# A change to a kernel

A Trainium2 kernel in raw Bass. Each change is traced through the code before it is run; then its result is given, and at the end why.

## The inputs

From the reference program:

~~~python
kernel_name = 'mk_decoder_postln_d1_seqx_r8_22f5be'
~~~

The reference program's inputs, by name, type and shape:

~~~text
x: float32 [4, 256, 256]
ctx_1024: float32 [4, 64, 128]
L0_attn_ln_in_w: float32 [256]
L0_attn_in_proj_w: float32 [1024, 256]
L0_attn_conv_w: float32 [512, 4]
L0_attn_conv_b: float32 [512]
L0_attn_x_proj_w: float32 [160, 512]
L0_attn_dt_ln_w: float32 [128]
L0_attn_b_ln_w: float32 [16]
L0_attn_c_ln_w: float32 [16]
L0_attn_dt_proj_w: float32 [512, 128]
L0_attn_dt_proj_b: float32 [512]
L0_attn_A_log: float32 [512, 16]
L0_attn_D_param: float32 [512]
L0_attn_out_proj_w: float32 [256, 512]
L0_attn_ln_ff_w: float32 [256]
L0_attn_router_w: float32 [8, 256]
L0_attn_w1: float32 [8, 704, 256]
L0_attn_w3: float32 [8, 704, 256]
L0_attn_w2: float32 [8, 256, 704]
L0_xattn_Wq: float32 [256, 2048]
L0_xattn_Wk: float32 [128, 2048]
L0_xattn_Wv: float32 [128, 2048]
L0_xattn_Wo: float32 [2048, 256]
L0_xattn_gq: float32 [128]
L0_xattn_gk: float32 [128]
L0_ffn_w_gate: float32 [704, 256]
L0_ffn_w_up: float32 [704, 256]
L0_ffn_w_down: float32 [256, 704]
L0_ffn_up_reorder_index: int32 [256]
L0_ffn_down_reorder_index: int32 [704]
~~~

## The kernel

This version passes the check below. Parts that the changes do not touch are left out, as marked.

~~~python
from contextlib import ExitStack
import numpy as np
import concourse.bass as bass
from concourse import mybir
F32, BF16 = mybir.dt.float32, mybir.dt.bfloat16
I32, U32 = mybir.dt.int32, mybir.dt.uint32
ALU, ACT, AX = mybir.AluOpType, mybir.ActivationFunctionType, mybir.AxisListType
P = 128
BATCH, SEQ, D = 4, 256, 256
T = BATCH * SEQ
TILES = T // P
HALF_TILES = TILES // 2
KD = D // P
HALF = 512
# ... lines 15 to 18 left out
E, FF = 8, 704
FCH = -(-FF // P)
MOE_W = 3 * FCH * D
OUT_TILES = 2 * TILES + E - 1
IN_TILES = OUT_TILES + 2
PICKS = 2 * TILES
COLS = IN_TILES + IN_TILES % 2
DE = D + E
HEADS, DH, KV, CTX = 16, 128, 64, 128
PAIRS = HEADS // 2
KVT = BATCH * KV
FPAD = FCH * P
FP8_MAX = 448.0
ROUND_AT = 2.0 ** 20
LEAST_ADDED = 1.5 * 2.0 ** 14
NOT_SIGN = 0x7FFFFFFF
ARENA_KB = 181
C_BUFS = 4
ADD_TRANSPOSED = True
UNITS = 2 * NS * (CI // 2)
LANE_AT = {}
for _name, _n in LANES:
# ... lines 41 to 45 left out
def build(nc, inp, out):
    with ExitStack() as ctx:
# ... lines 48 to 52 left out
        def view(at_kb, shape, dt=F32, rows=P):
            size = int(np.prod(shape)) * (2 if dt == BF16 else 4)
            assert at_kb * 1024 + size <= ARENA_KB * 1024 and size % 4 == 0
            at = int(at_kb * 256)
            v = arena[0:rows, at:at + size // 4]
            if dt != F32:
                v = v.bitcast(dt)
            dims = ["a", "b", "c"][:len(shape)]
            if len(shape) > 1:
                v = v.rearrange(f"p ({' '.join(dims)}) -> p {' '.join(dims)}", **dict(zip(dims[1:], shape[1:])))
            return v
# ... lines 64 to 70 left out
        ident = sb("ident", [P, P])
# ... lines 72 to 74 left out
        neg_half = sb("neg_half", [P, P])
# ... lines 76 to 121 left out
        bounds = sb("bounds", [P, E + 1], I32)
# ... lines 123 to 130 left out
        bn = sb("bn", [P, TILES, 6])
        mv = sb("mv", [P, TILES, 2])
# ... lines 133 to 139 stand in the diff
        x1T, x_now, q_junk = view(147, [KD, T]), view(155, [2, KD, P]), view(157, [2, HALF])
        shift, soft, pT = view(163, [2, HEADS, KV]), view(171, [2, HEADS, KV]), view(0, [2, PAIRS, P])
        gqk = sb("gqk", [P, 1])
        k_ms = sb("k_ms", [P, 2 * HEADS])
        k_rs = sb("k_rs", [P, 2 * HEADS])
        top = sb("top", [P, 2, HEADS])
        q_ms = sb("q_ms", [P, 2, HEADS])
        q_rs = sb("q_rs", [P, 2, HEADS])
        total_e = sb("total_e", [P, 2, HEADS])
        up_row, down_row = view(96, [D]), view(97, [FF])
        up_equal, down_equal = view(104.5, [KD, D]), view(106.5, [FCH, FF])
        down_diag, up_diag = view(90, [FCH, P]), view(93, [KD, P])
        up_mask, down_mask = sb("up_mask", [P, D]), view(96, [FPAD])
        w_raw = [view(72.5, [FCH, D]), view(78.5, [FCH, D]), view(84.5, [KD, FF])]
        w_size = [view(66.5, [FCH * D]), view(66.5, [FCH * D]), view(90, [KD * FF])]
        w_fp8 = [view(34.5, [FCH, D], BF16), view(37.5, [FCH, D], BF16), view(116.5, [KD, FPAD], BF16)]
        w_fp8T = [view(73.5, [KD, FPAD], BF16), view(76.5, [KD, FPAD], BF16), view(84.5, [FCH, D], BF16)]
        diag = [view(87.5, [FCH, P]), view(66.5, [FCH, P]), view(69.5, [KD, P])]
        scale_rows = [view(56.5, [FPAD]), view(59.5, [FPAD]), view(62.5, [D])]
        x_in, x_size = view(66.5, [2, D]), view(68.5, [2, D])
        qx, qxT = view(32.5, [TILES, D], BF16), view(36.5, [KD, T], BF16)
        gate_s, up_s = view(0, [2, FF]), view(6, [2, FF])
        prod, t_in, t_size = view(12, [FF]), view(15, [FF]), view(18, [FF])
        t_fp8, t_fp8T = view(21, [FPAD], BF16), view(23, [FCH, P], BF16)
# ... lines 164 to 183 left out
        ident16 = sb("ident16", [P, P], BF16)
# ... lines 185 to 187 left out
        ps = ctx.enter_context(nc.psum_tensor("ps", [P, 8, HALF], F32))
        names = """ld_x ld_small ld_win ld_proj consts pads sumsq1 ms_ready rstd
# ... lines 190 to 192 left out
            scan_done hc_done y_summed ym_done ymT_psum ymT_done out_psum dve_chain ld_cols tables zero_set res_done sumsq3 hn_done hn_stored
            win_scaled routing routing_psum ld_out logit_sub y_free marked route_psum
# ... lines 195 to 201 stand in the diff
            tT_done y2_psum y2_read y_scaled attn_chain ff_chain bn5 eps5 rstd_out out_done stored""".split()
# ... lines 203 to 210 stand in the diff
                sp.dma_start(dst, src).then_inc(s[signal], 16)
            load(x[:, :, :], inp["x"].rearrange("b s d -> (b s) d").rearrange("(i p) d -> p i d", p=P), "ld_x")
# ... lines 213 to 225 left out
            sp.wait_ge(s["zero_set"], 1)
            load(hn_rows[0:1, :], zero[:, :], "hn_stored")
            sp.wait_ge(s["conv_out"], CI)
            load(w_out[:, :, 0:D], inp["w_out"], "ld_out")
            def load_weights(e):
                sp.dma_start(w_moe[e % 2], inp["w_moe"][e]).then_inc(s[f"ld_w{e % 2}"], 16)
# ... lines 232 to 234 left out
            sp.wait_ge(s["c_scaled"], 1)
            sp.dma_start(c_dram, c_rows).then_inc(s["c_stored"], 16)
            sp.wait_ge(s["c_stored"], 16)
            for m in range(C_BUFS):
                load_c_row(m)
            sp.wait_ge(s["dt_psum"], 2 * CI)
            sp.wait_ge(s["b_scaled"], 2)
            load_weights(0)
            sp.wait_ge(s["softplus"], CI)
            load(ctxT, inp["ctxT"], "ld_v")
            load(w_v, inp["w_v"], "ld_v")
            sp.wait_ge(s["dtxT_psum"], 2 * CI)
            load_weights(1)
            for m in range(C_BUFS, 2 * NS):
                sp.wait_ge(s["hc_done"], 2 * (m - C_BUFS) + 2)
                load_c_row(m)
            for half in range(2):
# ... lines 252 to 257 stand in the diff
            sp.wait_ge(s["routed"], 1)
            for e in range(1, E - 1):
                done = sp.value_load(bounds[0:1, e:e + 1], min_val=1, max_val=OUT_TILES)
                sp.wait_ge(s["y_ready"], done + 1)
                load_weights(e + 1)
            total = sp.value_load(bounds[0:1, E:E + 1], min_val=E, max_val=OUT_TILES)
            sp.wait_ge(s["y_stored"], total * 16)
            for half in range(2):
                for k in range(2):
                    at = 1 + k * T + half * HALF
# ... lines 268 to 270 left out
            for half in range(2):
                tiles = slice(half * TILES // 2, (half + 1) * TILES // 2)
                sp.wait_ge(s["out_done"], (half + 1) * TILES // 2)
                sp.dma_start(o[:, tiles, :], x[:, tiles, :]).then_inc(s["stored"], 16)
            sp.wait_ge(s["stored"], 32)
        @block.gpsimd
        def _(pool):
            pool.memset(ident[:, :], 0.0).then_inc(s["pads"], 1)
# ... lines 279 to 324 left out
            for unit in range(UNITS):
# ... lines 326 to 330 left out
                pool.tensor_tensor(in_chunks(hC[:, unit % 2, :]), in_chunks(h[:, unit % 2, :]),
                                   c_bc[:, m % C_BUFS, :].unsqueeze(1).to_broadcast([P, 2, HALF]), ALU.mult).then_inc(s["hc_done"], 1)
            pool.wait_ge(s["ld_idx"], 48)
            pool.wait_ge(s["da_ready"], UNITS)
            for m, name in enumerate(("w_gate", "w_up")):
                for c in range(FCH):
                    pool.indirect_dma_start(w_raw[m][:, c, :], None, inp[name], bass.IndirectOffsetOnAxis(gather_at[:, c:c + 1].bitcast(U32), 0))\
                        .then_inc(s[f"gathered_w{m}"], 16)
            for half in range(2):
                tiles = slice(half * HALF_TILES, (half + 1) * HALF_TILES)
                pool.wait_ge(s["ms_ready"], 5 + half)
                pool.tensor_tensor(rs[:, tiles], ms[:, tiles], neg_half[:, tiles], ALU.pow).then_inc(s["rstd"], 1)
            def gather_rows(index):
                pool.indirect_dma_start(row_in, None, hn_rows[:, :], bass.IndirectOffsetOnAxis(index, 0)).then_inc(s["ld_rows"], 16)
# ... lines 345 to 369 stand in the diff
            rstd("eps3", "rstd_x1", 1, slice(0, TILES))
            pool.wait_ge(s["x1T_done"], 2)
            def place_tile(i, j):
                pool.wait_ge(s["q_psum"], 4 * i + 12)
# ... lines 374 to 376 left out
                ins.then_inc(s["x_now_ready"], 1)
            def query_rstd(i, j):
                pool.wait_ge(s["q_eps"], i + 1)
                pool.sem_inc(s["waited"], 1)
                pool.tensor_tensor(q_rs[:, j, :], q_ms[:, j, :], neg_half[:, 0:HEADS], ALU.pow).then_inc(s["q_rstd"], 1)
            def tile_rstd(i, j):
                pool.wait_ge(s["eps4"], i + 1)
                pool.sem_inc(s["waited"], 1)
                pool.tensor_tensor(tile_rs[:, j:j + 1], tile_var[:, j:j + 1], neg_half[:, 0:1], ALU.pow).then_inc(s["rstd_x2"], 1)
# ... lines 386 to 408 left out
        def _(act):
# ... lines 410 to 426 left out
            for n in range(4 * CI):
                c, half = divmod(n, 2)
                act.wait_ge(s["in_psum"], n + 1)
                src = ps[:, 4 + n % 4, :]
# ... lines 431 to 465 left out
            def decay_of(unit):
# ... lines 467 to 469 left out
                for k in range(2):
                    c = 2 * pair + k
                    ins = nc.scalar.activation(dA_b[:, unit % 2, 2 * k:2 * k + 2, 1:], dt_b[:, c, 2 * half:2 * half + 2, 1:], ACT.Exp,
                                               scale=a_neg[:, c, n:n + 1])
                ins.then_inc(s["da_ready"], 1)
            def input_rows(m, tiles):
# ... lines 476 to 478 left out
                for i in tiles:
                    act.wait_ge(s["dtxT_done"], HALF_TILES * half + i + 1)
                    nc.scalar.activation(sdtx[m % 2][:, i, :], dtxT[:, HALF_TILES * half + i, :], ACT.Identity,
                                         scale=b_tok[:, HALF_TILES * half + i, n:n + 1]).then_inc(s["sdtx_ready"], 1)
# ... lines 483 to 492 left out
            for half in range(2):
                for c in range(CI):
                    act.wait_ge(s["ymT_psum"], half * CI + c + 1)
                    nc.scalar.activation(ymT[half][:, c, :], ps[:, CI * half + c, :], ACT.Identity).then_inc(s["ymT_done"], 1)
            act.wait_ge(s["dbx_ready"], UNITS)
            act.dma_start(w_o, inp["w_o"]).then_inc(s["ld_o"], 16)
            def normed(tiles, turn):
                act.wait_ge(s["rstd"], turn)
                for i in tiles:
                    nc.scalar.activation(hn[:, i, :], res[:, i, :], ACT.Identity, scale=rs[:, i:i + 1]).then_inc(s["hn_done"], 1)
            for i in range(TILES):
                act.wait_ge(s["res_done"], i + 1)
                nc.scalar.activation(hn[:, i, :], res[:, i, :], ACT.Square, accum_out=ms[:, i:i + 1]).then_inc(s["sumsq3"], 1)
                if i == HALF_TILES + 1:
                    normed(range(HALF_TILES), 3)
            step = 0
            def take_values(n):
                act.wait_ge(s["kv_psum"], n + 1)
                nc.scalar.activation(vT[:, 2 * n:2 * n + 2, :], ps[:, 2 + n % 6, :].rearrange("p (a b) -> p a b", a=2), ACT.Identity).then_inc(s["kv_out"], 1)
# ... lines 512 to 514 left out
            for n in range(2, PAIRS):
                take_values(n)
            act.wait_ge(s["logit_sub"], 1)
            nc.scalar.activation(prob[:, :, :], best[:, :, :], ACT.Exp).then_inc(s["a_exp"], 1)
            def take_values_times_output(n, bank):
# ... lines 520 to 531 stand in the diff
                with act.Fori(first, last) as j:
                    for q in range(FCH // 2):
# ... lines 534 to 562 stand in the diff
                nc.scalar.activation(qk[n % KD][:, :, 2 * pair:2 * pair + 2, :].rearrange("p b h t -> p h b t"),
                                     ps[:, 2 + step % 6, :].rearrange("p (h b t) -> p h b t", h=2, b=BATCH), ACT.Identity).then_inc(s["kv_out"], 1)
                step += 1
            act.wait_ge(s["x1T_psum"], 2)
            nc.scalar.activation(x1T[:, 1, :], ps[:, 2:4, :].rearrange("p a b -> p (a b)"), ACT.Identity).then_inc(s["x1T_done"], 1)
            def mean_squares(i, j, groups):
                for g in groups:
                    act.wait_ge(s["q_psum"], 4 * i + g + 17)
                    act.wait_ge(s["q_squared"], 4 * i + g + 1)
                    if g == 0:
                        act.wait_ge(s["q_rstd"], i + 1)
                    for hd in range(4):
                        ins = nc.scalar.activation(q_junk[:, g % 2, hd * DH:(hd + 1) * DH], ps[:, g % 2, hd * DH:(hd + 1) * DH], ACT.Square,
                                                   scale=float(DH) ** -0.5, accum_out=q_ms[:, j, 4 * g + hd:4 * g + hd + 1])
                    ins.then_inc(s["q_squared"], 1)
# ... lines 578 to 580 left out
            def take_transposed_probs(i, j):
                act.wait_ge(s["attn_psum"], i + 1)
                for half in range(2):
                    act.wait_ge(s["pT_psum"], 2 * i + half + 5)
                    nc.scalar.activation(pT[:, j, 4 * half:4 * half + 4, :], ps[:, 4 + half, :].rearrange("p (a b) -> p a b", b=P),
                                         ACT.Identity).then_inc(s["pT_done"], 1)
# ... lines 587 to 630 left out
        def _(dve):
            chain = [0]
            def link(ins):
                chain[0] += 1
                ins.then_inc(s["dve_chain"], 1)
                dve.wait_ge(s["dve_chain"], chain[0])
# ... lines 637 to 652 left out
            for c in range(CI):
                if c == CI - 1:
                    dve.wait_ge(s["indexed"], KD + FCH)
                    diagonals(up_diag, up_col[:, :], KD).then_inc(s["counted"], 1)
                    diagonals(down_diag, down_col[:, :], FCH).then_inc(s["counted"], 1)
# ... lines 658 to 663 left out
                for k in range(1, TAPS):
                    ins = nc.vector.scalar_tensor_tensor(acc, xpad[:, c, :, k:k + SEQ], tap(k), acc, ALU.mult, ALU.add)
# ... lines 666 to 668 left out
                        ins.then_inc(s["conv_acc"], 1)
            dve.wait_ge(s["spread_psum"], 2)
# ... lines 671 to 694 stand in the diff
                    dve.sem_inc(s["quantised"], 1)
            quantise(2)
# ... lines 697 to 700 left out
            for g, (at, width) in enumerate(groups):
                dst = ms[:, (g + 1) * TILES:(g + 2) * TILES]
                link(nc.vector.tensor_reduce(dst, sq[:, :, at:at + width], axis=AX.X, op=ALU.add))
                nc.vector.tensor_scalar(dst, dst, 1.0 / width, 1e-6, ALU.mult, ALU.add).then_inc(s["ms_ready"], 1)
            link(nc.vector.tensor_tensor(x_rms[:, :], ms[:, 0:TILES], rs[:, 0:TILES], ALU.mult))
            dve.wait_ge(s["routing_psum"], 1)
            nc.vector.tensor_tensor(x_logit[:, :, :], ps[:, 4, 0:TILES * E].rearrange("p (i e) -> p i e", e=E),
                                    x_rms[:, :].unsqueeze(2).to_broadcast([P, TILES, E]), ALU.mult).then_inc(s["routing"], 1)
# ... lines 709 to 739 left out
            def scan_of(unit):
# ... lines 741 to 745 left out
                nc.vector.tensor_tensor_scan(h[:, k, :], dA[:, k, :], ps[:, 2 * k:2 * k + 2, :].rearrange("p a b -> p (a b)"), 0.0,
                                             ALU.mult, ALU.add).then_inc(s["scan_done"], 1)
# ... lines 748 to 757 left out
            def mean_square(tiles):
                dve.wait_ge(s["sumsq3"], tiles.stop)
                nc.vector.tensor_scalar(ms[:, tiles], ms[:, tiles], 1.0 / D, 1e-6, ALU.mult, ALU.add).then_inc(s["ms_ready"], 1)
            for i in range(TILES):
                dve.wait_ge(s["out_psum"], i + 1)
                nc.vector.tensor_tensor(res[:, i, :], x[:, i, :], ps[:, i, 0:D], ALU.add).then_inc(s["res_done"], 1)
                link(nc.vector.tensor_tensor(logit[:, i, :], x_logit[:, i, :], ps[:, i, D:DE], ALU.add))
                link(nc.vector.max(best[:, i, :], logit[:, i, :]))
# ... lines 766 to 771 stand in the diff
            for k in range(2):
                ins = nc.vector.tensor_tensor(picked[:, k, :, :], iota_e[:, :].unsqueeze(1).to_broadcast([P, TILES, E]),
                                              best_f[:, :, k:k + 1].to_broadcast([P, TILES, E]), ALU.is_equal)
            link(ins)
            link(nc.vector.tensor_tensor(both[:, :, :].rearrange("p e i -> p i e"), picked[:, 0, :, :], picked[:, 1, :, :], ALU.add))
            flat = lambda t: t[:, :, :].rearrange("p e i -> p (e i)")
            nc.vector.tensor_tensor_scan(flat(up_to), flat(same_e), flat(both), 0.0, ALU.mult, ALU.add).then_inc(s["marked"], 1)
            mean_square(slice(HALF_TILES, TILES))
            dve.wait_ge(s["route_psum"], 1)
            link(nc.vector.tensor_scalar(count_i[:, :], ps[:, 0, 0:E], float(P - 1), None, ALU.add))
# ... lines 782 to 801 left out
            nc.vector.tensor_scalar(bounds[:, 1:E + 1], count[:, 1, :], 1.0 / P, None, ALU.mult).then_inc(s["routed"], 1)
            dve.wait_ge(s["route_psum"], 3)
            index = lambda g: ps[:, 0, g * COLS:(g + 1) * COLS]
            link(nc.vector.tensor_copy(pos_of[:, :], index(0)))
            nc.vector.scalar_tensor_tensor(row_of[:, :], index(1), float(P), pos_of[:, :], ALU.mult, ALU.add).then_inc(s["routed"], 1)
            dve.wait_ge(s["routed"], 2)
            nc.vector.scalar_tensor_tensor(result_of[:, :], index(2), float(T), row_of[:, :], ALU.mult, ALU.add).then_inc(s["routed"], 1)
# ... lines 809 to 812 left out
            nc.vector.tensor_tensor(best[:, :, :], best[:, :, :], rs[:, 0:TILES].unsqueeze(2).to_broadcast([P, TILES, 8]), ALU.mult).then_inc(s["logit_sub"], 1)
# ... lines 814 to 817 left out
            dve.sem_inc(s["xT_psum"], 1)
# ... lines 819 to 822 left out
            def take_transposed(tile):
                dve.wait_ge(s["xT_psum"], tile + 2)
                nc.vector.tensor_tensor(xT, ps[:, 7, 0:D].rearrange("p (k n) -> p k n", k=KD),
                                        cols[:, 3:5].unsqueeze(2).to_broadcast([P, KD, P]), ALU.mult).then_inc(s["xT_done"], 1)
# ... lines 827 to 833 stand in the diff
                        three = slice(3 * half, 3 * half + 3)
# ... lines 835 to 840 stand in the diff
            link(nc.vector.reciprocal(stat[:, 2, :], stat[:, 1, :]))
            link(nc.vector.tensor_tensor(prob[:, :, :], prob[:, :, :], stat_of(2), ALU.mult))
            last = 0
# ... lines 844 to 853 stand in the diff
                        dve.wait_ge(s["gate_act"], j * (FCH // 2) + q + 1)
# ... lines 855 to 859 left out
                    dve.wait_ge(s["y_free"], j + 1)
                    nc.vector.tensor_copy(y_row, ps[:, 6, 0:D]).then_inc(s["y_ready"], 1)
# ... lines 862 to 881 stand in the diff
                for k in range(2):
                    for n, i in enumerate(tiles):
                        if k:
                            dve.wait_ge(s["x1_sum"], half * TILES + n + 1)
                        nc.vector.scalar_tensor_tensor(x[:, i, :], y_got[k][:, i, :], prob[:, i, k:k + 1], x[:, i, :], ALU.mult, ALU.add).then_inc(s["x1_sum"], 1)
# ... lines 887 to 889 left out
            def variances(stats, eps, tiles):
# ... lines 891 to 894 left out
                nc.vector.tensor_scalar(ms[:, tiles], mv[:, tiles, 1:2].rearrange("p a b -> p (a b)"), 1e-5, None, ALU.add).then_inc(s[eps], 1)
# ... lines 896 to 904 left out
            dve.wait_ge(s["x1T_psum"], 1)
            nc.vector.tensor_copy(x1T[:, 0, :], ps[:, 0:2, :].rearrange("p a b -> p (a b)")).then_inc(s["x1T_done"], 1)
# ... lines 907 to 915 left out
                nc.vector.tensor_tensor(shift[:, j, :, :], scores, over(top, j), ALU.subtract).then_inc(s["s_taken"], 1)
            def add_epsilon(i, j):
                dve.wait_ge(s["q_squared"], 4 * i + 6)
                nc.vector.tensor_scalar(q_ms[:, j, :], q_ms[:, j, :], 1e-5, None, ALU.add).then_inc(s["q_eps"], 1)
# ... lines 920 to 1048 left out
        def _(pe):
# ... lines 1050 to 1072 left out
            def spread_diagonals(diagonals, chunks, bank):
                for at in range(0, chunks, 4):
                    n = min(4, chunks - at)
                    ins = nc.tensor.matmul(ps[:, bank + at // 4, 0:n * P], ones[:, :], diagonals[:, at:at + n, :].rearrange("p a b -> p (a b)"), start=True, stop=True)
                ins.then_inc(s["spread_psum"], 1)
# ... lines 1078 to 1149 left out
            def sum_states(unit):
                pair = unit % 2
                pe.wait_ge(s["hc_done"], unit + 1)
                for k in range(2):
                    for i in range(HALF_TILES):
                        at = k * HALF + i * P
# ... lines 1156 to 1189 left out
            kv = [0]
            def kv_bank():
                if kv[0] >= 6:
                    pe.wait_ge(s["kv_out"], kv[0] - 5)
                kv[0] += 1
                return 2 + (kv[0] - 1) % 6
            def values(n):
                bank = kv_bank()
# ... lines 1198 to 1200 left out
            def values_times_output(n, bank):
                for b in range(2 * (n % 2), 2 * (n % 2) + 2):
                    for hd in range(2):
                        ins = nc.tensor.matmul(ps[hd * KV:(hd + 1) * KV, bank, (b % 2) * D:(b % 2 + 1) * D], vT[:, 2 * (n // 2) + hd, b * KV:(b + 1) * KV],
                                               w_o[:, 2 * (n // 2) + hd, :], start=True, stop=True)
                ins.then_inc(s["kv_psum"], 1)
# ... lines 1207 to 1219 left out
            width = 2 * COLS
            for n in range(PICKS):
                pe.wait_ge(s["marked"], n + 2)
                nc.tensor.matmul(ps[:, 0, 0:width], at_pos[:, n, :], at_tile[:, n, 0:2, :].rearrange("p g m -> p (g m)"),
                                 start=(n == 0), stop=(n == PICKS - 1))
            for n in range(TILES, PICKS):
                ins = nc.tensor.matmul(ps[:, 0, width:width + COLS], at_pos[:, n, :], at_tile[:, n, 2, :],
                                       start=(n == TILES), stop=(n == PICKS - 1))
            ins.then_inc(s["route_psum"], 1)
            def transpose_fp8(turn, m):
                pe.wait_ge(s["quantised"], (2, 3, 1)[m])
                pe.wait_ge(s["tables"], 12)
# ... lines 1232 to 1238 stand in the diff
            def transpose_rows(tile):
                pe.wait_ge(s["ld_rows"], 16 * tile + 16)
                pe.wait_ge(s["xT_done"], tile + 1)
# ... lines 1242 to 1260 stand in the diff
                pe.wait_ge(s[f"ld_w{e % 2}"], 16 * (e // 2 + 1))
                with pe.Fori(first, last) as j:
                    pe.wait_ge(s["xT_done"], j + 2)
                    for q in range(FCH // 2):
                        pe.wait_ge(s["hid_done"], j * (FCH // 2) + q + 1 + q // 2)
                        for w, bank in ((w1, 2 * q), (w3, 2 * q + 1)):
                            for c in range(2):
                                for k in range(KD):
                                    at = (2 * q + c) * P
                                    ins = nc.tensor.matmul(ps[:, bank, c * P:(c + 1) * P], w[:, k, at:at + P], xT[:, k, :],
# ... lines 1271 to 1276 left out
                            pe.wait_ge(s["hid_done"], (j + 1) * (FCH // 2) + c // 2 + 1)
                        ins = nc.tensor.matmul(ps[:, 6, 0:D], hid[:, c, :], w2[:, c, :], start=(c == 0), stop=(c == FCH - 1))
# ... lines 1279 to 1310 stand in the diff
                pair, k = divmod(n, KD)
                pe.wait_ge(s["kv_out"], 3 * PAIRS + 9 + pair)
                for hd in range(2):
                    ins = nc.tensor.matmul(ps[:, bank, hd * KVT:(hd + 1) * KVT], w_qT[:, 2 * pair + hd, k * P:(k + 1) * P], kT[:, 2 * pair + hd, :],
                                           start=True, stop=True)
                ins.then_inc(s["kv_psum"], 1)
            pe.wait_ge(s["kv_out"], kv[0])
            for i in range(TILES):
                pe.wait_ge(s["x1_done"], i + 1)
                for k in range(KD):
                    ins = nc.tensor.transpose(ps[:, 2 * k + i // 4, (i % 4) * P:(i % 4 + 1) * P], x[:, i, k * P:(k + 1) * P], ident[:, :])
                    if i == TILES - 1:
                        ins.then_inc(s["x1T_psum"], 1)
            pe.wait_ge(s["x1T_done"], 2)
            pe.wait_ge(s["ld_q"], 16)
            def scores_of(i, j, b):
                pe.wait_ge(s["x_now_ready"], i + 1)
                pe.wait_ge(s["s_taken"], i + 1)
# ... lines 1329 to 1333 left out
                ins.then_inc(s["s_psum"], 1)
# ... lines 1335 to 1341 left out
            def transpose_probs(i, j):
                pe.wait_ge(s["s_soft"], i + 3)
                for half in range(2):
                    pe.wait_ge(s["pT_done"], 2 * i + half + 1)
                    for n in range(4):
                        at = 8 * half + 2 * n
# ... lines 1348 to 1413 left out
def kernel(**inputs):
# ... lines 1415 to 1424 left out
    def index(v):
        return v.view(np.int32)[::2] if v.dtype.itemsize == 8 else v.view(np.int32)
    w_moe = np.zeros((E, P, MOE_W), np.float32)
    for e in range(E):
        for k, name in enumerate(("w1", "w3")):
            at = k * KD * FPAD
# ... lines 1431 to 1457 left out
~~~

## The check

Each version is built for the chip and then run in the instruction-level simulator with its race detector on. The run must end, and the outputs must be finite and agree with the reference within bounds. A version can fail by a data race, a semaphore race, a deadlock, NaN or inf, wrong values, a read of memory that it has not written, or a refusal by the build. The simulator fills memory that was never written with NaN and refuses most reads of bytes that still belong to an earlier tile.

## Change 1, to the kernel above

~~~diff
--- before.py
+++ after.py
@@ -133,7 +133,7 @@
         ctxT = view(127.5, [KVT])
         vw = view(90.5, [PAIRS, BATCH, D])
         w_v, vT, w_o = view(119.5, [HEADS * DH]), view(131, [HEADS, KVT]), view(147, [HEADS, D])
-        w_k, k_raw, k_sq = view(40.5, [HEADS * DH]), view(131, [2, HEADS * DH]), view(147, [2, HEADS * DH])
+        w_k, k_raw, k_sq = view(40.5, [HEADS * DH]), view(131, [2, HEADS * DH]), view(48.5, [2, 2, HALF])
         kT = view(147, [HEADS, KVT])
         w_qT, w_q = view(0, [HEADS, D]), view(16.5, [KD, HEADS * DH])
         qk = [view(40.5, [BATCH, HEADS, KV]), view(123, [BATCH, HEADS, KV])]
@@ -195,7 +195,7 @@
             routed index_set ld_rows ld_w0 ld_w1 gathered0
             gathered1 xT_psum xT_done gu_psum gate_act hid_done y_psum y_ready y_stored x1_sum waited
             bn3 eps3 rstd_x1 x1_done ld_v ld_o ld_k ld_qT ld_q kv_psum kv_out k_squared
-            k_ms k_sqrt k_normed x1T_psum x1T_done x_now_ready q_psum q_squared q_eps q_rstd s_psum s_taken
+            k_ms k_normed x1T_psum x1T_done x_now_ready q_psum q_squared q_eps q_rstd s_psum s_taken
             s_shifted s_exp s_soft pT_psum pT_done attn_psum attn_taken eps4 rstd_x2 ld_idx ld_down gathered_w0
             gathered_w1 iota_done counted spread_psum spread_done quantised wT_psum wT_done x_quant xT8_psum xT8_done
             ff_psum ff_read ff_gate ff_in t_scaled t_in_ready t_size_ready x2_stats x2_chain prod_done t_done t_psum
@@ -203,8 +203,11 @@
         s = {n: sem(n) for n in names}
         block = ctx.enter_context(nc.Block())
         HID_BUFS = 3
-        VW_STEPS = [4, 2, 2, 0, 2, 0, 2, 0, 4]
-        FP8_TURNS = {3: 2, 5: 0, 7: 1}
+        VW_STEPS = {0: 6, 1: 4, 2: 4, 3: 2}
+        FP8_TURNS = {4: 2, 5: 0, 7: 1}
+        K_AT, KT_AT, QK_AT = 3 * PAIRS, 4 * PAIRS, 5 * PAIRS
+        QUARTERS = range(4)
+        K_TURNS, KT_TURNS, NORM_TURNS = {3 + q: q for q in QUARTERS}, {6: 0, 7: 1}, {4 + q: q for q in QUARTERS}
         @block.sync
         def _(sp):
             def load(dst, src, signal):
@@ -252,6 +255,7 @@
                 tiles = slice(half * HALF_TILES, (half + 1) * HALF_TILES)
                 sp.wait_ge(s["hn_done"], (half + 1) * HALF_TILES)
                 sp.dma_start(hn_rows[1 + half * HALF:1 + (half + 1) * HALF, :].rearrange("(i p) d -> p i d", p=P), hn[:, tiles, :]).then_inc(s["hn_stored"], 16)
+            sp.wait_ge(s["xT_psum"], 2)
             load(w_k, inp["w_k"], "ld_k")
             sp.wait_ge(s["hn_stored"], 48)
             load(w_qT, inp["w_qT"], "ld_qT")
@@ -345,25 +349,41 @@
             pool.wait_ge(s["routed"], 2)
             pool.wait_ge(s["hn_stored"], 48)
             gather_rows(row_of[:, 0:1])
+            pool.wait_ge(s["gathered_w1"], FCH * 16)
+            pool.tensor_tensor(w_raw[1], w_raw[1], up_mask[:, :].unsqueeze(1).to_broadcast([P, FCH, D]), ALU.mult).then_inc(s["index_set"], 1)
             pool.wait_ge(s["xT_psum"], 2)
             gather_rows(row_of[:, 1:2])
             pool.wait_ge(s["routed"], 3)
-            total = pool.value_load(bounds[0:1, E:E + 1], min_val=E, max_val=OUT_TILES)
-            with pool.Fori(0, total) as j:
+            def normalise_keys(q):
+                pool.wait_ge(s["k_ms"], q + 1)
+                both_halves = lambda t: t[:, :].rearrange("p (j h) -> p j h", j=2)[:, :, 4 * q:4 * q + 4]
+                pool.tensor_tensor(both_halves(k_rs), both_halves(k_ms), neg_half[:, 0:8].rearrange("p (j h) -> p j h", j=2), ALU.pow).then_inc(s["k_normed"], 1)
+                pool.wait_ge(s["k_normed"], 2 * q + 1)
+                pool.wait_ge(s["kv_out"], K_AT + 2 * q + 2)
+                heads = k_raw.rearrange("p j (h d) -> p j h d", d=DH)[:, :, 4 * q:4 * q + 4, :]
+                pool.tensor_tensor(heads, heads, both_halves(k_rs).unsqueeze(3).to_broadcast([P, 2, 4, DH]), ALU.mult).then_inc(s["k_normed"], 1)
+            def move_rows(j):
                 pool.wait_ge(s["xT_psum"], j + 3)
                 pool.sem_inc(s["waited"], 1)
                 pool.tensor_copy(row_now[:, :], row_of[:, bass.ds(j + 2, 1)]).then_inc(s["index_set"], 1)
-                pool.wait_ge(s["index_set"], 2 * j + 1)
+                pool.wait_ge(s["index_set"], 2 * j + 2)
                 pool.sem_inc(s["waited"], 1)
                 gather_rows(row_now[:, 0:1])
                 pool.wait_ge(s["y_ready"], j + 2)
                 pool.sem_inc(s["waited"], 1)
                 pool.tensor_copy(result_now[:, :], result_of[:, bass.ds(j, 1)]).then_inc(s["index_set"], 1)
-                pool.wait_ge(s["index_set"], 2 * j + 2)
+                pool.wait_ge(s["index_set"], 2 * j + 3)
                 pool.sem_inc(s["waited"], 1)
                 pool.indirect_dma_start(moe_out[:, :], bass.IndirectOffsetOnAxis(result_now[:, 0:1], 0), y_row, None).then_inc(s["y_stored"], 16)
                 pool.wait_ge(s["y_stored"], j * 16 + 16)
                 pool.sem_inc(s["y_free"], 1)
+            last = 0
+            for e in range(E):
+                if e in NORM_TURNS:
+                    normalise_keys(NORM_TURNS[e])
+                first, last = last, pool.value_load(bounds[0:1, e + 1:e + 2], min_val=1, max_val=OUT_TILES)
+                with pool.Fori(first, last) as j:
+                    move_rows(j)
             def rstd(eps, done, turn, tiles):
                 pool.wait_ge(s[eps], turn)
                 pool.tensor_tensor(rs[:, tiles], ms[:, tiles], neg_half[:, tiles], ALU.pow).then_inc(s[done], 1)
@@ -520,12 +540,29 @@
                 act.wait_ge(s["kv_psum"], PAIRS + n + 1)
                 nc.scalar.activation(vw[:, n // 2, 2 * (n % 2):2 * (n % 2) + 2, :], ps[:, bank, :].rearrange("p (a b) -> p a b", a=2),
                                      ACT.Identity).then_inc(s["kv_out"], 1)
+            def take_keys(q, banks):
+                if q >= 2:
+                    act.wait_ge(s["k_ms"], q - 1)
+                for j in range(2):
+                    act.wait_ge(s["kv_psum"], K_AT + 2 * q + j + 1)
+                    nc.scalar.activation(k_sq[:, q % 2, j, :], ps[:, banks[j], :], ACT.Square, scale=float(DH) ** -0.5).then_inc(s["k_squared"], 1)
+                    nc.scalar.activation(k_raw[:, j, q * HALF:(q + 1) * HALF], ps[:, banks[j], :], ACT.Identity).then_inc(s["kv_out"], 1)
+            def take_transposed_keys(q, banks):
+                for half in range(2):
+                    n = 2 * q + half
+                    act.wait_ge(s["kv_psum"], KT_AT + n + 1)
+                    nc.scalar.activation(kT[:, 2 * n:2 * n + 2, :], ps[:, banks[half], :].rearrange("p (a b) -> p a b", a=2), ACT.Identity,
+                                         scale=gqk[:, 0:1]).then_inc(s["kv_out"], 1)
             step = 0
             last = 0
             for e in range(E):
-                for n in range(VW_STEPS[e]):
-                    take_values_times_output(step, (4, 5, 2, 3)[n])
+                for n in range(VW_STEPS.get(e, 0)):
+                    take_values_times_output(step, (4, 5, 2, 3, 4, 5)[n] if e == 0 else 2 + n)
                     step += 1
+                if e in K_TURNS:
+                    take_keys(K_TURNS[e], (2, 3) if e in KT_TURNS else (4, 5))
+                if e in KT_TURNS:
+                    take_transposed_keys(KT_TURNS[e], (4, 5))
                 if e == 0:
                     act.wait_ge(s["routed"], 1)
                 first, last = last, act.value_load(bounds[0:1, e + 1:e + 2], min_val=1, max_val=OUT_TILES)
@@ -534,29 +571,13 @@
                         act.wait_ge(s["gu_psum"], j * (FCH // 2) + q + 1)
                         act.wait_ge(s["hid_done"], j * (FCH // 2) + q + 1)
                         nc.scalar.activation(act_g3[:, q, :], ps[:, 2 * q, 0:2 * P], ACT.Silu).then_inc(s["gate_act"], 1)
-            for n in range(VW_STEPS[E]):
-                take_values_times_output(step, (4, 5, 2, 3)[n])
-                step += 1
-            step += PAIRS
-            for n in range(8):
-                act.wait_ge(s["kv_psum"], step + 1)
-                bank = 2 + step % 6
-                at = (n % 4) * HALF
-                nc.scalar.activation(k_sq[:, n // 4, at:at + HALF], ps[:, bank, :], ACT.Square, scale=float(DH) ** -0.5).then_inc(s["k_squared"], 1)
-                nc.scalar.activation(k_raw[:, n // 4, at:at + HALF], ps[:, bank, :], ACT.Identity).then_inc(s["kv_out"], 1)
-                step += 1
-            act.wait_ge(s["k_ms"], 1)
-            nc.scalar.activation(k_rs[:, :], k_ms[:, :], ACT.Sqrt).then_inc(s["k_sqrt"], 1)
-            for n in range(PAIRS):
-                if n % 3 == 0:
-                    m = n // 3
-                    act.wait_ge(s["spread_psum"], 3 + m)
-                    width = (FCH, FCH, KD)[m] * P
-                    nc.scalar.activation(scale_rows[m], ps[:, 0:2, :].rearrange("p a b -> p (a b)")[:, 0:width], ACT.Identity).then_inc(s["spread_done"], 1)
-                act.wait_ge(s["kv_psum"], step + 1)
-                nc.scalar.activation(kT[:, 2 * n:2 * n + 2, :], ps[:, 2 + step % 6, :].rearrange("p (a b) -> p a b", a=2), ACT.Identity,
-                                     scale=gqk[:, 0:1]).then_inc(s["kv_out"], 1)
-                step += 1
+            for m in range(3):
+                act.wait_ge(s["spread_psum"], 3 + m)
+                width = (FCH, FCH, KD)[m] * P
+                nc.scalar.activation(scale_rows[m], ps[:, 0:2, :].rearrange("p a b -> p (a b)")[:, 0:width], ACT.Identity).then_inc(s["spread_done"], 1)
+                if m < 2:
+                    take_transposed_keys(2 + m, (2 + 2 * m, 3 + 2 * m))
+            step = QK_AT
             for n in range(KD * PAIRS):
                 act.wait_ge(s["kv_psum"], step + 1)
                 pair = n // KD
@@ -671,24 +692,29 @@
             nc.vector.tensor_scalar(up_mask[:, :], ps[:, 2, 0:D], 1.0, None, ALU.min).then_inc(s["spread_done"], 1)
             nc.vector.tensor_scalar(down_mask, ps[:, 0:2, :].rearrange("p a b -> p (a b)")[:, 0:FPAD], 1.0, None, ALU.min).then_inc(s["spread_done"], 1)
             dve.wait_ge(s["spread_done"], 2)
-            def quantise(m, parts=(0, 1, 2)):
+            def quantise(m, parts=range(6)):
                 mask, chunks, width = ((up_mask[:, :], FCH, D), (up_mask[:, :], FCH, D), (down_mask[:, 0:FF], KD, FF))[m]
                 w, size = w_raw[m], w_size[m][:, 0:chunks * width].rearrange("p (a b) -> p a b", b=width)
                 largest, inverse, scale = (v[:, m, 0:chunks] for v in (w_max, w_inv, w_scale))
                 if 0 in parts:
                     dve.wait_ge(*((s["gathered_w0"], FCH * 16), (s["gathered_w1"], FCH * 16), (s["ld_down"], 16))[m])
                     link(nc.vector.tensor_tensor(w, w, mask.unsqueeze(1).to_broadcast([P, chunks, width]), ALU.mult))
+                if 1 in parts:
+                    if m == 1:
+                        dve.wait_ge(s["index_set"], 1)
                     link(nc.vector.tensor_reduce(largest, w, axis=AX.X, op=ALU.max, apply_absolute_value=True))
                     link(nc.vector.tensor_scalar(scale, largest, 1.0 / FP8_MAX, None, ALU.mult))
                     link(nc.vector.reciprocal(inverse, scale))
-                if 1 in parts:
+                if 2 in parts:
                     for c in range(chunks):
                         ins = nc.vector.tensor_scalar(w[:, c, :], w[:, c, :], inverse[:, c:c + 1], None, ALU.mult)
                     link(ins)
+                if 3 in parts:
                     link(nc.vector.tensor_scalar(size.bitcast(I32), w.bitcast(I32), NOT_SIGN, None, ALU.bitwise_and))
                     link(nc.vector.tensor_scalar(size, size, ROUND_AT, LEAST_ADDED, ALU.mult, ALU.max))
-                if 2 in parts:
+                if 4 in parts:
                     link(nc.vector.tensor_tensor(w, w, size, ALU.add))
+                if 5 in parts:
                     link(nc.vector.tensor_tensor(w_fp8[m][:, :, 0:width], size, w, ALU.subtract))
                     if m == 2:
                         link(nc.vector.memset(w_fp8[m][:, :, FF:], 0.0))
@@ -766,6 +792,7 @@
                 ins = nc.vector.max_index(best_at[:, i, :], best[:, i, :], logit[:, i, :])
                 if i == HALF_TILES:
                     mean_square(slice(0, HALF_TILES))
+                    quantise(0, (0,))
             link(ins)
             link(nc.vector.tensor_copy(best_f[:, :, :], best_at[:, :, 0:2]))
             dve.wait_ge(s["tables"], 12)
@@ -827,7 +854,7 @@
             def take_fp8(turn, m):
                 for half in range(2):
                     dve.wait_ge(s["wT_psum"], 2 * turn + half + 1)
-                    src = ps[:, 4 + half, 0:FPAD // 2].bitcast(BF16)
+                    src = ps[:, 2 + half, 0:FPAD // 2].bitcast(BF16)
                     if m < 2:
                         ins = nc.vector.tensor_scalar(w_fp8T[m][:, half, :], src, up_col[:, half:half + 1], None, ALU.mult)
                     else:
@@ -835,6 +862,15 @@
                         ins = nc.vector.tensor_tensor(w_fp8T[m][:, three, :], src.rearrange("p (a b) -> p a b", b=D),
                                                       down_col[:, three].unsqueeze(2).to_broadcast([P, 3, D]), ALU.mult)
                     ins.then_inc(s["wT_done"], 1)
+            def sum_squares(q):
+                dve.wait_ge(s["k_squared"], 2 * q + 2)
+                for j in range(2):
+                    at = j * HEADS + 4 * q
+                    ins = nc.vector.tensor_reduce(k_ms[:, at:at + 4], k_sq[:, q % 2, j, :].rearrange("p (h d) -> p h d", d=DH), axis=AX.X, op=ALU.add)
+                link(ins)
+                both_halves = k_ms[:, :].rearrange("p (j h) -> p j h", j=2)[:, :, 4 * q:4 * q + 4]
+                nc.vector.tensor_scalar(both_halves, both_halves, 1e-5, None, ALU.add).then_inc(s["k_ms"], 1)
+            quantise(0, (1,))
             take_transposed(0)
             dve.wait_ge(s["a_exp"], 2)
             link(nc.vector.tensor_reduce(stat[:, 1, :], prob[:, :, :], axis=AX.X, op=ALU.add))
@@ -844,10 +880,12 @@
             for e in range(E):
                 if e in FP8_TURNS:
                     take_fp8(sorted(FP8_TURNS).index(e), FP8_TURNS[e])
-                if 1 <= e <= 3:
-                    quantise(0, (e - 1,))
-                if 4 <= e <= 6:
-                    quantise(1, (e - 4,))
+                if e in NORM_TURNS:
+                    sum_squares(NORM_TURNS[e])
+                if e < 2:
+                    quantise(0, ((2, 3), (4, 5))[e])
+                if e in (2, 3, 6):
+                    quantise(1, {2: (1, 2), 3: (3, 4), 6: (5,)}[e])
                 first, last = last, dve.value_load(bounds[0:1, e + 1:e + 2], min_val=1, max_val=OUT_TILES)
                 with dve.Fori(first, last) as j:
                     for q in range(FCH // 2):
@@ -862,20 +900,6 @@
             link(nc.vector.tensor_tensor(w_scale[:, 1, :], w_scale[:, 1, :], down_one[:, :], ALU.mult))
             for m, chunks in enumerate((FCH, FCH, KD)):
                 diagonals(diag[m], w_scale[:, m, 0:chunks], chunks).then_inc(s["counted"], 1)
-            for n in range(8):
-                dve.wait_ge(s["k_squared"], n + 1)
-                ins = nc.vector.tensor_reduce(k_ms[:, 4 * n:4 * n + 4], k_sq[:, n // 4, (n % 4) * HALF:(n % 4 + 1) * HALF].rearrange("p (h d) -> p h d", d=DH),
-                                              axis=AX.X, op=ALU.add)
-            link(ins)
-            nc.vector.tensor_scalar(k_ms[:, :], k_ms[:, :], 1e-5, None, ALU.add).then_inc(s["k_ms"], 1)
-            dve.wait_ge(s["k_sqrt"], 1)
-            dve.wait_ge(s["kv_out"], 3 * PAIRS + 8)
-            link(nc.vector.reciprocal(k_rs[:, :], k_rs[:, :]))
-            for quarter in range(4):
-                heads = slice(quarter * HEADS // 4, (quarter + 1) * HEADS // 4)
-                k_heads = k_raw.rearrange("p j (h d) -> p j h d", d=DH)[:, :, heads, :]
-                k_rstd = k_rs[:, :].rearrange("p (j h) -> p j h", j=2)[:, :, heads].unsqueeze(3).to_broadcast([P, 2, HEADS // 4, DH])
-                nc.vector.tensor_tensor(k_heads, k_heads, k_rstd, ALU.mult).then_inc(s["k_normed"], 1)
             for half in range(2):
                 dve.wait_ge(s[f"gathered{half}"], 32)
                 tiles = range(half * 4, half * 4 + 4)
@@ -1232,7 +1256,7 @@
                 for half in range(2):
                     for n in range(FCH):
                         src = w_fp8[m][:, n, half * P:(half + 1) * P] if m < 2 else w_fp8[m][:, n % KD, (3 * half + n // KD) * P:(3 * half + n // KD + 1) * P]
-                        ins = nc.tensor.transpose(ps[:, 4 + half, n * P // 2:(n + 1) * P // 2].bitcast(BF16), src, ident16[:, :])
+                        ins = nc.tensor.transpose(ps[:, 2 + half, n * P // 2:(n + 1) * P // 2].bitcast(BF16), src, ident16[:, :])
                     ins.then_inc(s["wT_psum"], 1)
             step = 0
             pe.wait_ge(s["ld_o"], 16)
@@ -1242,19 +1266,43 @@
                 for k in range(KD):
                     ins = nc.tensor.transpose(ps[:, 7, k * P:(k + 1) * P], row_in[:, k * P:(k + 1) * P], ident[:, :])
                 ins.then_inc(s["xT_psum"], 1)
-            for n in range(VW_STEPS[0]):
+            def keys(q, banks):
+                pe.wait_ge(s["ld_k"], 16)
+                for j in range(2):
+                    nc.tensor.matmul(ps[:, banks[j], :], ctxT[:, j * P:(j + 1) * P], w_k[:, q * HALF:(q + 1) * HALF], start=True, stop=True).then_inc(s["kv_psum"], 1)
+            def transpose_keys(q, banks):
+                pe.wait_ge(s["k_normed"], 2 * q + 2)
+                for half in range(2):
+                    for hd in range(2):
+                        for j in range(2):
+                            at = (4 * q + 2 * half + hd) * DH
+                            ins = nc.tensor.transpose(ps[:, banks[half], hd * KVT + j * P:hd * KVT + (j + 1) * P], k_raw[:, j, at:at + DH], ident[:, :])
+                    ins.then_inc(s["kv_psum"], 1)
+            for n in range(4):
                 pe.wait_ge(s["kv_out"], (3, 4, 7, 8)[n])
                 values_times_output(n, (4, 5, 2, 3)[n])
+            transpose_rows(0)
+            for n in range(4, VW_STEPS[0]):
+                pe.wait_ge(s["kv_out"], PAIRS + n - 3)
+                values_times_output(n, n)
             step = VW_STEPS[0]
-            transpose_rows(0)
-            pe.wait_ge(s["kv_out"], PAIRS + VW_STEPS[0])
+            pe.wait_ge(s["kv_out"], PAIRS + 4)
             pe.wait_ge(s["routed"], 1)
             for e in range(E):
+                taken = K_AT + 2 * K_TURNS[e] + 2 if e in KT_TURNS and e in K_TURNS else PAIRS + step + 2
                 if e in FP8_TURNS:
                     transpose_fp8(sorted(FP8_TURNS).index(e), FP8_TURNS[e])
-                for n in range(VW_STEPS[e] if e else 0):
-                    values_times_output(step, 4 + n)
+                for n in range(VW_STEPS[e] if 0 < e <= 3 else 0):
+                    values_times_output(step, 2 + n)
                     step += 1
+                if e in K_TURNS:
+                    keys(K_TURNS[e], (2, 3) if e in KT_TURNS else (4, 5))
+                if e in KT_TURNS:
+                    transpose_keys(KT_TURNS[e], (4, 5))
+                if e in (1, 2, 3, 6):
+                    pe.wait_ge(s["kv_out"], taken)
+                if e in FP8_TURNS:
+                    pe.wait_ge(s["wT_done"], 2 * sorted(FP8_TURNS).index(e) + 2)
                 w1, w3, w2 = (w_moe[e % 2][:, k * FCH * D:(k + 1) * FCH * D].rearrange("p (k n) -> p k n", k=kk) for k, kk in ((0, KD), (1, KD), (2, FCH)))
                 first = pe.value_load(bounds[0:1, e:e + 1], min_val=0, max_val=OUT_TILES - 1)
                 last = pe.value_load(bounds[0:1, e + 1:e + 2], min_val=1, max_val=OUT_TILES)
@@ -1279,32 +1327,16 @@
                     ins.then_inc(s["y_psum"], 1)
             pe.wait_ge(s["y_ready"], last + 1)
             pe.wait_ge(s["xT_done"], last + 2)
-            for n in range(VW_STEPS[E]):
-                values_times_output(step, (4, 5, 2, 3)[n])
-                step += 1
-            kv[0] += 2 * PAIRS
             pe.wait_ge(s["ld_rows"], last * 16 + 32)
-            pe.wait_ge(s["ld_k"], 16)
-            pe.wait_ge(s["kv_out"], kv[0])
-            for n in range(8):
-                bank = kv_bank()
-                ins = nc.tensor.matmul(ps[:, bank, :], ctxT[:, (n // 4) * P:(n // 4 + 1) * P], w_k[:, (n % 4) * HALF:(n % 4 + 1) * HALF], start=True, stop=True)
-                ins.then_inc(s["kv_psum"], 1)
             pe.wait_ge(s["wT_done"], 6)
-            for n in range(PAIRS):
-                if n % 3 == 0:
-                    m = n // 3
-                    pe.wait_ge(s["counted"], 3 + m)
-                    if m:
-                        pe.wait_ge(s["spread_done"], 2 + m)
-                    spread_diagonals(diag[m], (FCH, FCH, KD)[m], 0)
-                pe.wait_ge(s["k_normed"], 1 + n // (PAIRS // 4))
-                bank = kv_bank()
-                for hd in range(2):
-                    for j in range(2):
-                        at = (2 * n + hd) * DH
-                        ins = nc.tensor.transpose(ps[:, bank, hd * KVT + j * P:hd * KVT + (j + 1) * P], k_raw[:, j, at:at + DH], ident[:, :])
-                ins.then_inc(s["kv_psum"], 1)
+            for m in range(3):
+                pe.wait_ge(s["counted"], 3 + m)
+                if m:
+                    pe.wait_ge(s["spread_done"], 2 + m)
+                spread_diagonals(diag[m], (FCH, FCH, KD)[m], 0)
+                if m < 2:
+                    transpose_keys(2 + m, (2 + 2 * m, 3 + 2 * m))
+            kv[0] = QK_AT
             pe.wait_ge(s["ld_qT"], 16)
             for n in range(KD * PAIRS):
                 bank = kv_bank()
~~~

### Trace

1. The diff, hunk by hunk.
- `k_sq` moves from 147 KiB to 48.5 KiB, shape [2,2,512].
- `k_sqrt` is dropped. `VW_STEPS` becomes {0:6,1:4,2:4,3:2}, `FP8_TURNS` {4:2,5:0,7:1}, and the key turns are new.
- SP waits `xT_psum` 2 before loading `w_k`.
- Pool masks `w_raw[1]`, shifts the `index_set` counts by one, splits its loop per expert and gains `normalise_keys`.
- ACT and PE take keys and key transposes inside the expert loop. The tail shrinks to three spreads and two key transposes.
- DVE `quantise` is cut into six parts on new turns, gains `sum_squares`, and reads fp8 transposes from banks 2 and 3.

2. `k_sq` bytes: 2·2·512·4 = 8 KiB, so 48.5 to 56.5. `w_k` ends at 48.5 and `scale_rows[0]` starts at 56.5. `qk[0]` covers 40.5 to 56.5 but is written after `kv_psum` passes 40. The chain `k_squared`, `k_ms`, `k_normed`, transposes, `kv_psum` orders the last `k_sq` read before that. Whether an unprinted view sits at 48.5 cannot be seen.

3. `kv_out` and `kv_psum` counts. Values give 8 and value-times-output 6+4+4+2 = 16, reaching 24 = `K_AT`. Keys at e=3..6 give 8, reaching 32 = `KT_AT`. Key transposes at e=6, e=7 and two in the tail give 8, reaching 40 = `QK_AT`. At e=6 `keys(3)` comes before `transpose_keys(0)` on PE and on ACT, so the numbering is kept. The later wait `3 * PAIRS + 9 + pair` = 33+pair still names kT pair `pair`.

4. Do PSUM banks collide inside the expert loop? Gate and up use 0 to 5, y uses 6, rows use 7. The y matmul for c=4 waits `hid_done` (j+1)·3+3, so all six gate/up banks have been read at the expert boundary.
- e=0: steps 0..5 use 4,5,2,3,4,5. Step 4 waits `kv_out` 9 and step 5 waits 10, which free banks 4 and 5.
- e=1: steps 6..9 use banks 2..5; `taken` = 8+6+2 = 16 covers banks 2 and 3.
- e=3: steps 14,15 use 2,3 and keys use 4,5; `taken` = 24.
- e=6: keys in 2,3 with `taken` = 24+6+2 = 32; transposes in 4,5.
- e=4, 5, 7: fp8 in 2,3 behind `wT_done`; keys in 4,5.

Banks 4 and 5 have no direct wait. Their next use is q=2, which waits `j * (FCH // 2) + q + 1 + q // 2` = 3j+4. Reaching that count needs the Silu of q=0, queued on ACT behind the takes. The Trainium skill's page on PSUM calls the ScalarE queue strict FIFO. The banks hold.

5. Does the key pipeline hang? `take_keys(0)` at e=3 feeds `sum_squares(0)` at DVE e=4, then Pool e=4, then PE `transpose_keys(0)` at e=6, which waits `k_normed` 2. `take_keys(2)` at e=5 waits `k_ms` 1, given at DVE e=4. The tail waits `k_normed` 6 and 8, given by Pool at e=6 and e=7. No producer turn comes after its consumer turn. `index_set` is 1 for the mask, then 2j+2 and 2j+3, as waited.

6. `k_raw` (131 to 147) lies over `vT`. The first write is at e=3 after `kv_psum` 25, so all 24 earlier matmul groups have finished, the 16 that read `vT` among them. `kT` (147 to 163) lies over `w_o`, whose last reader is step 15 at e=3; `kT` is written from e=6. Both are ordered.

7. The value products move much earlier, so where does `vw` write? `view(90.5, [PAIRS, BATCH, D])` is 8·4·256·4 = 32 KiB, hence 90.5 to 122.5. Step n writes 2 KiB at 90.5+2n KiB: step 0 at 90.5, step 6 at 102.5, step 12 at 114.5, step 13 at 116.5 to 118.5, step 14 at 118.5 to 120.5, step 15 at 120.5 to 122.5.

What else lives there late? `w_fp8[2]` is `view(116.5, [KD, FPAD], BF16)`: 2·768·2 = 3 KiB, 116.5 to 119.5. Steps 13 and 14 together cover all of it.

8. When is `w_fp8[2]` read? DVE writes it in the early `quantise(2)`. Its reader is `transpose_fp8(..., 2)`, whose source is `w_fp8[m][:, n % KD, ...]`. Before the change it ran at e=3, when 4+2+2 = 8 steps had been issued; steps 12 to 15 came in the tail. After the change `FP8_TURNS` puts m=2 at e=4. By then e=2 has done steps 10..13 and e=3 steps 14,15. Could the overwrite still be pending? No: at e=3 PE waits `kv_out` 24, so steps 13 and 14 have landed before PE reaches e=4. The read is ordered, and it reads `vw` data. No printed line refills `w_fp8[2]`.

9. What does PE then read? Each fp32 of `vw` is seen as two bf16 words. The upper half is a plausible number; the lower half is mantissa bits, effectively random. Such a word has an all-ones exponent about once in 256. There are 768 lower halves per partition, so about 3 inf or NaN words per partition and some hundreds in all, besides values near 1e38. `take_fp8` multiplies them by `down_col` into `w_fp8T[2]`, by its name and its `KD, FF` source the down weights of the closing feed-forward. NaN in a contraction spreads over its output rows.

10. Is the overwrite a race instead? The DVE write precedes the ACT write through `routed`, which ACT awaits at e=0, and the PE read follows by `kv_out`. All three are ordered, so a race detector has nothing to report here. The bytes were written, so an unwritten read is not reported either.

11. Remaining places. `w_fp8T[1]` (76.5 to 79.5) reaches into `w_raw[1]` at 78.5, but `quantise(1)` ends at e=6 and the take is at e=7. `w_size[0]` and `w_size[1]` share 66.5; parts 3 to 5 of m=0 end at e=1 and part 3 of m=1 starts at e=3. The `pow` with `neg_half` replaces square root and reciprocal, with the same value if `neg_half` holds -0.5. Pool touches only SBUF in the new lines.

12. Weighing: the loss of `w_fp8[2]` is certain on every schedule and silent to the ordering checks. Given raw fp32 mantissas read as bf16, non-finite numbers are expected ahead of merely wrong finite ones. Overlap with unprinted views remains possible but unshown. The forecast is NaN or inf arising from the down-projection weights.

Verdict before the run: it produces NaN or inf (chance of passing: 4 in 100).

### Result

The version produced NaN or inf.

~~~text
NonfiniteError: ps has 200 nan elements, 0.20345052083333334%
~~~

## Trying a fix

Steps 7 to 9 found it: `vw` steps 13 and 14 overwrite `w_fp8[2]` before its e=4 transposes. The 0.2034% makes 200 NaNs out of 98304 = 128·768, one half's bf16 view of `ps`; 49152 mantissa halves over 256 predict about 192.

~~~diff
--- before.py
+++ after.py
@@ -205,5 +205,5 @@
         HID_BUFS = 3
         VW_STEPS = {0: 6, 1: 4, 2: 4, 3: 2}
-        FP8_TURNS = {4: 2, 5: 0, 7: 1}
+        FP8_TURNS = {2: 2, 5: 0, 7: 1}
         K_AT, KT_AT, QK_AT = 3 * PAIRS, 4 * PAIRS, 5 * PAIRS
         QUARTERS = range(4)
@@ -1293,4 +1293,5 @@
                 if e in FP8_TURNS:
                     transpose_fp8(sorted(FP8_TURNS).index(e), FP8_TURNS[e])
+                    pe.wait_ge(s["wT_done"], 2 * sorted(FP8_TURNS).index(e) + 2)
                 for n in range(VW_STEPS[e] if 0 < e <= 3 else 0):
                     values_times_output(step, 2 + n)
@@ -1302,6 +1303,4 @@
                 if e in (1, 2, 3, 6):
                     pe.wait_ge(s["kv_out"], taken)
-                if e in FP8_TURNS:
-                    pe.wait_ge(s["wT_done"], 2 * sorted(FP8_TURNS).index(e) + 2)
                 w1, w3, w2 = (w_moe[e % 2][:, k * FCH * D:(k + 1) * FCH * D].rearrange("p (k n) -> p k n", k=kk) for k, kk in ((0, KD), (1, KD), (2, FCH)))
                 first = pe.value_load(bounds[0:1, e:e + 1], min_val=0, max_val=OUT_TILES - 1)
~~~

At e=2 the transposes read `w_fp8[2]` before step 13 is issued, and ACT writes `vw` only after that step's `kv_psum`. Step 10 reuses bank 2, so the `wT_done` wait moves ahead of the value products. DVE takes the halves at the start of its own e=2, so no cycle arises. The risks are an unprinted view near 84.5 KiB, where `w_fp8T[2]` is now written earlier, and a second hidden overlap from the change. Chance of passing: 80 in 100.

The patched version passed the check.

The run confirms that transposing `w_fp8[2]` at e=2, ahead of steps 13 and 14, cures the fault in the simulator; the patched version was not run on a chip. The feared view near 84.5 KiB did no harm the check could see. All key turns stay; the m=2 turn moves from e=4 to e=2. The patch also moves the `wT_done` wait at every fp8 turn: PE now awaits it before the value products at e=2, before the keys at e=5 and before the key transposes at e=7. Only at e=2 does the earlier place of the wait guard a reuse of banks 2 and 3, since the keys at e=5 and the key transposes at e=7 go to banks 4 and 5.

## Why change 1 failed

The deciding rule comes from the code's own hand-placed views: between the write that fills a buffer and the last read of that data, nothing may write another view of the bytes it needs. In the passing kernel the m=2 transpose ran at e=3, after only 8 value-times-output steps, and steps 12 to 15 stood in the tail. A chip would be harmed too, since the ordered waits put the overwrite before the read; no chip run is shown.

The trace in hindsight. Steps 7 to 9 decided it: the byte ranges, the new turns, and the mantissa halves read as bf16. One false detail stands in step 4: "e=4, 5, 7: fp8 in 2,3 behind `wT_done`; keys in 4,5". In the failing version `K_TURNS` covers e=3 to 6, so e=7 has no keys; banks 4 and 5 there hold `transpose_keys(1)`. The conclusion survives.

Step 2 left open whether an unprinted view meets `k_sq` at 48.5; the patched version keeps `k_sq` there and passes, so such a view did no harm the check could see. Step 4 leans on left-out `hid_done` lines, step 11 on the unseen value of `neg_half`; the pass speaks for both.

To carry over. When work is moved earlier in a kernel with hand-placed overlapping views, list each moved write's byte range and check that every buffer sharing it has either had its last read by then or is filled only after the last read of the moved data. Waits that order the overwrite before the read hide the fault from race checks.
